# A change to a kernel

A Trainium2 kernel in Tile for eight cores. Each change is traced through the code before it is run; then its result is given, and at the end why.

## The inputs

From the reference program:

~~~python
kernel_name = 'mk_hybrid_d1_jaxref_r8_9868c2'
~~~

The reference program's inputs, by name, type and shape, before any split over the cores:

~~~text
L0_attn_a_x: bfloat16 [2, 1024, 128]
L0_attn_a_W_query: bfloat16 [128, 128]
L0_attn_a_W_key: bfloat16 [128, 128]
L0_attn_a_W_value: bfloat16 [128, 128]
L0_attn_a_W_proj: bfloat16 [128, 128]
L0_attn_a_b_proj: bfloat16 [128]
L0_attn_b_in_proj_w: bfloat16 [384, 128]
L0_attn_b_in_proj_b: bfloat16 [384]
L0_attn_b_out_w: bfloat16 [128, 128]
L0_attn_b_out_b: bfloat16 [128]
L0_ffn_Wr: bfloat16 [8, 128]
L0_ffn_br: bfloat16 [8]
L0_ffn_Wl1: bfloat16 [8, 128, 512]
L0_ffn_bl1: bfloat16 [8, 512]
L0_ffn_Wl2: bfloat16 [8, 256, 128]
L0_ffn_bl2: bfloat16 [8, 128]
L0_ffn_biases_N: bfloat16 [8]
~~~

## The kernel

This version passes the check below. Lines that stand in the diff are not repeated here, as marked.

~~~python
import numpy as np
import ml_dtypes
# ... lines 3 to 10 stand in the diff
BIG = -1.0e30
P = 128
COMBOS = (
    ((0, 0, 0, 4),),
    ((1, 0, 0, 4),),
    ((2, 0, 1, 4), (6, 192, 3, 4)),
    ((3, 0, 1, 4), (7, 192, 3, 4)),
    ((4, 0, 2, 4), (5, 128, 2, 4)),
)
def input_shard_spec():
    return {"L0_attn_a_x": ("core_a", None, None)}
def _bf(a):
    return np.asarray(a, dtype=np.float32).astype(ml_dtypes.bfloat16)
def _tables():
    rows = np.zeros((8, 16, 1536), np.float32)
# ... lines 26 to 32 stand in the diff
        rows[pid, 2, :1024] = _bf(j).astype(np.float32)
        rows[pid, 3, :1024] = 1
        for s in range(4):
            rows[pid, 4 + s, :1024] = (j >= 32) & (wj // 4 == s) & (wj % 4 >= cc)
        rows[pid, 8, :1024] = 1
        q = np.arange(256)
        s_of, i_of = q // 64, q % 64
        pos = (32 + 64 * (4 * s_of + cc) + i_of) % 1024
        special = pos < 32
        rows[pid, 0, 1024:1280] = (pos // 8) * 8
        rows[pid, 1, 1024:1280] = pos % 8
        rows[pid, 2, 1024:1280] = _bf(pos).astype(np.float32)
        rows[pid, 3, 1024:1280] = 1
        rows[pid, 0, 1280:] = 1
        rows[pid, 1, 1280:] = (pos // 8) * 8
        rows[pid, 2, 1280:] = pos % 8
        for s in range(4):
            rows[pid, 3 + s, 1280:] = s_of == s
        rows[pid, 7, 1280:] = special
        for s in range(4):
            p, par = s // 2, s % 2
            kp = pos[s * 64:(s + 1) * 64][:, None]
            qp = pos[s * 64:(s + 1) * 64][None, :]
            bad = (kp > qp) | ((kp < 32) & (qp >= 32))
            mask[pid, par * 64:par * 64 + 64, p * 64:p * 64 + 64] = np.where(bad, BIG, 0.0)
    ksel = np.zeros((128, 128), np.float32)
    for r in range(4):
        for k in range(9):
            ksel[k, 32 * r + 16 + k] = 1
    qsel = np.zeros((4, 128, 128), np.float32)
    for g in range(2):
        for e in range(2):
            for r in range(4):
                h = 8 * g + 2 * r + e
                slope = 2.0 ** (-8.0 * (h + 1) / 16)
                s1 = float(_bf(slope))
                s2 = slope - s1
                c = 32 * r + 16
                m = qsel[2 * g + e]
                m[0, c + 0] = s1
                m[0, c + 1] = s1
                m[0, c + 2] = s2
                m[1, c + 3] = -s1
                m[2, c + 3] = -s1
                for s in range(4):
                    m[3 + s, c + 4 + s] = BIG
                m[7, c + 8] = BIG
    selt = np.zeros((128, 36), np.float32)
    for jj in range(4):
        for d in range(9):
            selt[32 * jj + d, 9 * jj + d] = 1
    consts = np.concatenate(
        [np.eye(128), ksel, qsel[0], qsel[1], qsel[2], qsel[3], selt], axis=1
    )
    emask = np.zeros((128, 2), np.float32)
    emask[:, 0] = (np.arange(128) % 32) < 16
    emask[:, 1] = (np.arange(128) % 32) >= 16
    return _bf(rows), _bf(mask), _bf(consts), np.concatenate([np.eye(128), emask], axis=1).astype(np.float32)
def kernel(tc, ins, outs):
    from contextlib import ExitStack
    with ExitStack() as st:
        _body(st, tc, ins, outs)
def _body(st, tc, ins, outs):
    nc = tc.nc
    out = outs[0]
    x = ins["L0_attn_a_x"]
    rows_np, mask_np, consts_np, cf_np = _tables()
    rows_d = nc.inline_tensor(rows_np, name="k_rows")
    mask_d = nc.inline_tensor(mask_np, name="k_mask")
    consts_d = nc.inline_tensor(consts_np, name="k_consts")
    cf_d = nc.inline_tensor(cf_np, name="k_cf")
    sb = st.enter_context(tc.sbuf_pool(name="sb", bufs=1))
    wk = st.enter_context(tc.sbuf_pool(name="wk", bufs=3))
    pp = st.enter_context(tc.psum_pool(name="pp", bufs=3))
    pa = st.enter_context(tc.psum_pool(name="pa", bufs=1))
    def T(shape, dt, name):
        return sb.tile(shape, dt, name=name)
# ... lines 110 to 119 stand in the diff
    x2v = x[0].rearrange("(p r) d -> r p d", p=2)
    nc.sync.dma_start(out=xo16[0:64], in_=x2v[bass.ds(cc * 64 + 32, 64)])
# ... lines 122 to 154 stand in the diff
    nc.gpsimd.dma_start(out=brr[:, 0:1], in_=ins["L0_ffn_br"][:].rearrange("(e o) -> e o", o=1))
    nc.gpsimd.dma_start(out=brr[:, 1:2], in_=ins["L0_ffn_biases_N"][:].rearrange("(e o) -> e o", o=1))
# ... lines 157 to 163 stand in the diff
    nc.gpsimd.dma_start(out=bo[:], in_=ins["L0_attn_b_out_b"][:].partition_broadcast(P))
    ident = cst[:, 0:128]
    ksel = cst[:, 128:256]
    selt = cst[:, 768:804]
    identf = cf[:, 0:128]
# ... lines 169 to 252 stand in the diff
    isq8 = float(1.0 / np.sqrt(8.0))
    def attn_pair(u, g):
        pts = []
        for t in range(2):
            ps = PS()
            pv = ps[:].rearrange("p (a e q) -> p a e q", a=2, e=2)
            for a in range(2):
                r = 2 * t + a
                for kb, c0, s0, s1 in COMBOS[u]:
                    w = 64 * (s1 - s0)
                    nc.tensor.matmul(pv[:, a, :, c0:c0 + w], lhsT=kT[32 * r:32 * r + 32, g, 128 * kb:128 * kb + 128],
                                     rhs=qT[32 * r:32 * r + 32, g, :, 64 * s0:64 * s1], start=True, stop=True,
                                     tile_position=(32 * r, 0))
            pt = wk.tile([P, 2, 2, 256], BF16, tag="pt%d" % t, name="pt")
            nc.scalar.activation(pt[:].rearrange("p a e q -> p (a e q)"), ps[:], AF.Exp, scale=isq8)
            pts.append(pt)
        return pts
    def pv_pair(u, g, pts):
        for t in range(2):
            for kb, c0, s0, s1 in COMBOS[u]:
                w = 64 * (s1 - s0)
                for a in range(2):
                    for e in range(2):
                        jj = 2 * a + e
                        h = 8 * g + 4 * t + jj
                        nc.tensor.matmul(acc[32 * jj:32 * jj + 9, 2 * g + t, 64 * s0:64 * s1], lhsT=va[:, kb, h, 0:9],
                                         rhs=pts[t][:, a, e, c0:c0 + w], start=False, stop=False,
                                         tile_position=(0, 32 * jj), skip_group_check=True)
    def diag_s():
        pts = []
        for t in range(2):
            ps = PS()
            pv = ps[:].rearrange("p (a g e s q) -> p a g e s q", a=2, g=2, e=2, s=2)
            for a in range(2):
                nc.tensor.matmul(ps[:, 512 * a:512 * a + 512].rearrange("p (n c) -> p n c", n=4), lhsT=ident,
                                 rhs=msk[:].unsqueeze(1).broadcast_to([P, 4, 128]), start=True, stop=False, skip_group_check=True)
            for a in range(2):
                r = 2 * t + a
                for s in range(4):
                    par, p = s % 2, s // 2
                    for g in range(2):
                        nc.tensor.matmul(pv[64 * par:64 * par + 64, a, g, :, p], lhsT=kO[32 * r:32 * r + 32, g, 64 * s:64 * s + 64],
                                         rhs=qT[32 * r:32 * r + 32, g, :, 64 * s:64 * s + 64], start=False, stop=True,
                                         tile_position=(32 * r, 64 * par), skip_group_check=True)
            pt = wk.tile([P, 2, 2, 2, 2, 64], BF16, tag="pt%d" % t, name="ptd")
            nc.scalar.activation(pt[:].rearrange("p a g e s q -> p (a g e s q)"), ps[:], AF.Exp, scale=isq8)
            pts.append(pt)
        return pts
    def diag_pv(pts):
        for t in range(2):
            for g in range(2):
                for s in range(4):
                    par, p = s % 2, s // 2
                    for a in range(2):
                        for e in range(2):
                            jj = 2 * a + e
                            h = 8 * g + 4 * t + jj
                            nc.tensor.matmul(acc[32 * jj:32 * jj + 9, 2 * g + t, 64 * s:64 * s + 64], lhsT=vo[:, par, p, h, 0:9],
                                             rhs=pts[t][:, a, g, e, p], start=False, stop=False,
                                             tile_position=(0, 32 * jj), skip_group_check=True)
    jobs = [("d", 0, 0)] + [("m", u, g) for u in (0, 1, 2, 3, 4) for g in range(2)]
    prev = None
    for kind, u, g in jobs + [None and 0 or ("end", 0, 0)]:
        cur = None
        if kind == "d":
            cur = (diag_pv, (diag_s(),))
        elif kind == "m":
            cur = (pv_pair, (u, g, attn_pair(u, g)))
# ... lines 321 to 328 stand in the diff
    for k in range(2):
        nc.vector.tensor_scalar(wr2[:, k], wr8[:], wrl[:], None, ALU.subtract)
    nc.vector.tensor_copy(wr2[:, 0, 127:128], brr[:, 0:1])
    nc.vector.tensor_tensor(wr2[:, 1, 127:128], brr[:, 0:1], brr[:, 1:2], ALU.add)
    ps = PS()
    for k in range(2):
        nc.tensor.transpose(ps[:, 8 * k:8 * k + 8], wr2[:, k], identf[0:8, 0:8])
    wrT = T([P, 16], F32, "wrT")
    nc.vector.tensor_copy(wrT[:], ps[:, 0:16])
    ps = PS(BF16)
# ... lines 339 to 349 stand in the diff
    cb = T([P, 128], F32, "cb")
    nc.vector.tensor_tensor(cb[:], ps[:, 0:128], bo[:], ALU.add)
    nc.vector.tensor_scalar(cb[:], cb[:], 2.0, None, ALU.mult)
    ctxT = T([P, 4, 256], BF16, "ctxT")
    nc.vector.tensor_copy(ctxT[:, 0:2], acc[:, 0:2])
    nc.scalar.copy(ctxT[:, 2:4], acc[:, 2:4])
    ps = PS()
    for qt in range(2):
        for fb in range(4):
            o = 512 * qt + 36 * fb
            nc.tensor.matmul(ps[:, o:o + 36], lhsT=ctxT[:, fb, 128 * qt:128 * qt + 128], rhs=selt, start=True, stop=True)
# ... lines 361 to 374 stand in the diff
    ps = PS()
# ... lines 376 to 399 stand in the diff
        nc.vector.tensor_copy(sc[:], ps[:, 512:544].rearrange("p (k b e) -> p k b e", k=2, b=2))
        m8 = T([P, 2, 8], F32, nm + "m8")
        mk = T([P, 2, 8], F32, nm + "mk")
# ... lines 403 to 409 stand in the diff
        nc.vector.tensor_tensor(ms[:], mk[:], sc[:, :, 0], ALU.mult)
        nc.vector.tensor_reduce(sm[:], ms[:], AX.X, ALU.add)
        nc.vector.scalar_tensor_tensor(dd[:], sm[:].unsqueeze(2).broadcast_to([P, 2, 8]), -0.5, sc[:, :, 0], ALU.mult, ALU.add)
# ... lines 413 to 423 stand in the diff
                for m in range(2):
# ... lines 425 to 442 stand in the diff
        gt = T([P, 8, 2, 256], BF16, nm + "gt")
        for e2 in range(4):
            ps = PS()
            for ee in range(2):
                for m in range(2):
                    c = 512 * ee + 256 * m
                    nc.tensor.matmul(ps[:, c:c + 256], lhsT=w1[:, 2 * e2 + ee, 256 + 128 * m:256 + 128 * m + 128], rhs=xe[:, 2 * e2 + ee], start=True, stop=True)
            nc.vector.tensor_tensor(gt[:, 2 * e2:2 * e2 + 2].rearrange("p e m q -> p (e m q)"), ps[:], sa[:, 2 * e2:2 * e2 + 2].rearrange("p e m q -> p (e m q)"), ALU.mult)
            for ee in range(2):
                e = 2 * e2 + ee
# ... lines 453 to 466 stand in the diff
    x3T = tposed(xh3, "x3T")
    ps = PS()
    nc.tensor.matmul(ps[:, 0:256], lhsT=wiT[:, 0], rhs=x3T[:], start=True, stop=True)
    nc.tensor.matmul(ps[:, 256:512], lhsT=wiT[:, 1], rhs=x3T[:], start=True, stop=True)
    for k in range(2):
        nc.tensor.matmul(ps[:, 512 + 128 * k:640 + 128 * k], lhsT=x3T[:, 128 * k:128 * k + 128], rhs=wiT[:, 2], start=True, stop=True)
    qb = T([P, 2, 256], BF16, "qb")
    for e in range(2):
        nc.vector.tensor_scalar(qb[:, e], ps[:, 0:256], bi[:, 0:1], cf[:, 128 + e:129 + e], ALU.add, ALU.mult)
    kb_ = T([P, 256], BF16, "kb_")
    nc.scalar.copy(kb_[:], ps[:, 256:512])
    vb = T([P, 2, 8, 17], BF16, "vb")
    nc.gpsimd.memset(vb[:, :, :, 16:17], 1.0)
    nc.scalar.copy(vb[:, :, :, 0:16], ps[:, 512:768].rearrange("p (k h d) -> p k h d", k=2, h=8))
    pb = []
    for t in range(2):
        ps = PS()
        pv = ps[:].rearrange("p (a c) -> p a c", a=2)[:, :, 0:256].rearrange("p a (e s q) -> p a e s q", e=2, s=2)
        for a in range(2):
            r = 2 * t + a
            for s in range(4):
                par, p = s % 2, s // 2
                nc.tensor.matmul(pv[64 * par:64 * par + 64, a, :, p], lhsT=kb_[32 * r:32 * r + 32, 64 * s:64 * s + 64],
                                 rhs=qb[32 * r:32 * r + 32, :, 64 * s:64 * s + 64], start=True, stop=True,
                                 tile_position=(32 * r, 64 * par))
        pt = T([P, 2, 2, 2, 64], BF16, "pb%d" % t)
        nc.scalar.activation(pt[:].rearrange("p a e s q -> p a (e s q)"), ps[:].rearrange("p (a c) -> p a c", a=2)[:, :, 0:256], AF.Exp, scale=0.25)
        pb.append(pt)
    ps = PS()
    ov = ps[:].rearrange("p (b c) -> p b c", b=2)[:, :, 0:272].rearrange("p b (k h d) -> p b k h d", k=2, h=8)
    for t in range(2):
        for a in range(2):
            for e in range(2):
                h = 4 * t + 2 * a + e
                for s in range(4):
                    par, p = s % 2, s // 2
                    lo = 64 * par
# ... lines 504 to 510 stand in the diff
        nc.vector.tensor_tensor(cb16[sl].rearrange("p k (h d) -> p k h d", h=8), ov[sl, par, :, :, 0:16],
                                rlb[sl].unsqueeze(3).broadcast_to([64, 2, 8, 16]), ALU.mult)
    cbT = tposed(cb16, "cbT")
    ps = PS()
    for k in range(2):
        nc.tensor.matmul(ps[:, 512 * k:512 * k + 128], lhsT=cbT[:, 128 * k:128 * k + 128], rhs=wiT[:, 3], start=True, stop=True)
    x4 = T([P, 2, 128], F32, "x4")
# ... lines 518 to 542 stand in the diff
~~~

## The check

Each version is built for the chip and then run in the instruction-level simulator with its race detector on. The run must end, and the outputs must be finite and agree with the reference within bounds. A version can fail by a data race, a semaphore race, a deadlock, NaN or inf, wrong values, a read of memory that it has not written, or a refusal by the build. The simulator fills memory that was never written with NaN and refuses most reads of bytes that still belong to an earlier tile. Tile gives a tile its slot at its first write; tiles of one tag take their slots in the order in which the code first writes them, while other ready work may be reordered; a deadlock over slots is found when the kernel is built. The race detector takes semaphore waits and drains, with what follows from them, as order. Queue order serves between TensorE's matmuls and transposes, except in the row-tile case below; on another engine it does not order a compute instruction's write after an earlier compute instruction's read, whatever the distance. It also counts as data races, when nothing orders them, two engines on one PSUM bank and 32-partition quadrant, reads included; two matmuls from different row tiles of one tiling mode into one bank and quadrant; and two Pool instructions in which different Q7 cores both read or both write the same 16 partitions, the cores being counted from each operand's start partition. A wait on an engine's compute instruction covers its earlier compute instructions. Most reads of SBUF or PSUM bytes last written under another tensor's name are refused, padding included.

## Change 1, to the kernel above

~~~diff
--- before.py
+++ after.py
@@ -3,8 +3,16 @@
 import concourse.bass as bass
 import concourse.tile as tile
 from concourse import mybir
+from concourse.libnrt import (
+    TRN2_NUM_CORES_PER_NODE,
+    PhysicalAddress,
+    get_dma_mask_from_physical,
+    logical_to_physical_core_id,
+)
+from concourse.kernels.custom_comms.operand import DstId, remote_transfer
 F32 = mybir.dt.float32
 BF16 = mybir.dt.bfloat16
+F16 = mybir.dt.float16
 AF = mybir.ActivationFunctionType
 ALU = mybir.AluOpType
 AX = mybir.AxisListType
@@ -26,7 +34,8 @@
     mask = np.zeros((8, 128, 128), np.float32)
     for pid in range(8):
         cc = pid % 4
-        j = np.arange(1024)
+        col = np.arange(1024)
+        j = 256 * (col // 256) + 2 * (col % 128) + (col // 128) % 2
         wj = (j - 32) // 64
         rows[pid, 0, :1024] = (j // 8) * 8
         rows[pid, 1, :1024] = j % 8
@@ -110,10 +119,6 @@
     def PS(dt=F32):
         return pp.tile([P, 1024 if dt == F32 else 2048], dt, tag="ps", name="ps")
     nc.scalar.preload_act_table_set("natural_log_exp_and_others")
-    xm = T([P, 8, 128], BF16, "xm")
-    xr = x[0].rearrange("(k p) d -> p k d", p=P)
-    nc.sync.dma_start(out=xm[:, 0:4], in_=xr[:, 0:4])
-    nc.scalar.dma_start(out=xm[:, 4:8], in_=xr[:, 4:8])
     pid = nc.sync.partition_id()
     cc = pid & 3
     xo16 = T([P, 2, 128], BF16, "xo16")
@@ -122,33 +127,39 @@
     nc.sync.dma_start(out=xo16[64:96], in_=x2v[bass.ds(cc * 64 + 288, 32)])
     nc.sync.dma_start(out=xo16[96:128, 0], in_=x[0, bass.ds(cc * 64 + 320, 32)])
     nc.sync.dma_start(out=xo16[96:128, 1], in_=x[0, bass.ds(((cc + 13) & 15) * 64, 32)])
+    xm = T([P, 8, 128], BF16, "xm")
+    xr = x[0].rearrange("(c p t) d -> p c t d", c=4, t=2)
     cst = T([P, 804], BF16, "cst")
+    wqkv = T([P, 3, 128], BF16, "wqkv")
+    rows = T([P, 1536], BF16, "rows")
+    nc.vector.memset(rows[:], 0.0)
+    nc.scalar.dma_start(out=wqkv[:, 0], in_=ins["L0_attn_a_W_query"][:, :])
     nc.scalar.dma_start(out=cst[:], in_=consts_d[:])
-    wqkv = T([P, 3, 128], BF16, "wqkv")
-    nc.scalar.dma_start(out=wqkv[:, 0], in_=ins["L0_attn_a_W_query"][:, :])
-    nc.scalar.dma_start(out=wqkv[:, 1], in_=ins["L0_attn_a_W_key"][:, :])
+    nc.gpsimd.dma_start(out=wqkv[:, 1], in_=ins["L0_attn_a_W_key"][:, :])
     nc.gpsimd.dma_start(out=wqkv[:, 2], in_=ins["L0_attn_a_W_value"][:, :])
-    rows = T([P, 1536], BF16, "rows")
-    nc.gpsimd.memset(rows[:], 0.0)
     nc.sync.dma_start(out=rows[0:16, :], in_=rows_d[bass.ds(pid, 1)].rearrange("o r c -> (o r) c"))
+    nc.scalar.dma_start(out=xm[:, 0:2], in_=xr[:, 0])
     msk = T([P, 128], BF16, "msk")
     nc.sync.dma_start(out=msk[:], in_=mask_d[bass.ds(pid, 1)].rearrange("o r c -> (o r) c"))
+    nc.sync.dma_start(out=xm[:, 2:4], in_=xr[:, 1])
+    nc.sync.dma_start(out=xm[:, 4:8].rearrange("p (c t) d -> p c t d", c=2), in_=xr[:, 2:4])
     cf = T([P, 130], F32, "cf")
     nc.sync.dma_start(out=cf[:], in_=cf_d[:])
-    wproj = T([P, 128], BF16, "wproj")
-    nc.gpsimd.dma_start(out=wproj[:], in_=ins["L0_attn_a_W_proj"][:, :])
+    wproj16 = T([P, 128], BF16, "wproj16")
+    nc.gpsimd.dma_start(out=wproj16[:], in_=ins["L0_attn_a_W_proj"][:, :])
     bproj = T([P, 128], BF16, "bproj")
     nc.gpsimd.dma_start(out=bproj[:], in_=ins["L0_attn_a_b_proj"][:].partition_broadcast(P))
-    w1 = T([P, 8, 512], BF16, "w1")
+    w1b = T([P, 8, 512], BF16, "w1b")
     W1 = ins["L0_ffn_Wl1"]
-    nc.sync.dma_start(out=w1[0:127], in_=W1[:, 0:127].rearrange("e d h -> d e h"))
-    nc.sync.dma_start(out=w1[127:128], in_=ins["L0_ffn_bl1"][:, :].rearrange("(o e) h -> o e h", o=1))
+    nc.sync.dma_start(out=w1b[0:127], in_=W1[:, 0:127].rearrange("e d h -> d e h"))
+    nc.sync.dma_start(out=w1b[127:128], in_=ins["L0_ffn_bl1"][:, :].rearrange("(o e) h -> o e h", o=1))
     w1r = T([P, 8, 512], BF16, "w1r")
+    nc.gpsimd.memset(w1r[96:128], 0.0)
     nc.sync.dma_start(out=w1r[0:127], in_=W1[:, 127].partition_broadcast(127))
     w2 = T([P, 8, 2, 128], BF16, "w2")
-    nc.gpsimd.dma_start(out=w2[:], in_=ins["L0_ffn_Wl2"][:, :, :].rearrange("e (m h) d -> h e m d", h=P))
-    bl2 = T([8, 128], BF16, "bl2")
-    nc.gpsimd.dma_start(out=bl2[:], in_=ins["L0_ffn_bl2"][:, :])
+    nc.sync.dma_start(out=w2[:], in_=ins["L0_ffn_Wl2"][:, :, :].rearrange("e (m h) d -> h e m d", h=P))
+    bl2b = T([8, 128], BF16, "bl2b")
+    nc.gpsimd.dma_start(out=bl2b[:], in_=ins["L0_ffn_bl2"][:, :])
     wr8 = T([8, 128], BF16, "wr8")
     nc.gpsimd.dma_start(out=wr8[:], in_=ins["L0_ffn_Wr"][:, :])
     brr = T([8, 2], BF16, "brr")
@@ -157,7 +168,7 @@
     wi = T([P, 3, 128], BF16, "wi")
     nc.gpsimd.dma_start(out=wi[:], in_=ins["L0_attn_b_in_proj_w"][:, :].rearrange("(t c) d -> c t d", t=3))
     bi16 = T([P, 3], BF16, "bi16")
-    nc.gpsimd.dma_start(out=bi16[:], in_=ins["L0_attn_b_in_proj_b"][:].rearrange("(t c) -> c t", t=3), )
+    nc.gpsimd.dma_start(out=bi16[:], in_=ins["L0_attn_b_in_proj_b"][:].rearrange("(t c) -> c t", t=3))
     wo = T([P, 128], BF16, "wo")
     nc.gpsimd.dma_start(out=wo[:], in_=ins["L0_attn_b_out_w"][:, :])
     bo = T([P, 128], BF16, "bo")
@@ -169,84 +180,92 @@
     def qsel(g, e):
         o = 256 + 128 * (2 * g + e)
         return cst[:, o:o + 128]
-    epsb = T([P, 1], F32, "epsb")
-    nc.vector.memset(epsb[:], 1e-5)
+    nhalf = T([P, 4], F32, "nhalf")
+    nc.vector.memset(nhalf[:], -0.5)
     zz = T([P, 512], BF16, "zz")
     nc.gpsimd.memset(zz[:], 0.0)
-    wkp = T([P, 2, 4, 32], BF16, "wkp")
+    idh = T([P, 128], F16, "idh")
+    nc.vector.tensor_copy(idh[:], ident)
+    wqp = T([P, 2, 2, 4, 32], F16, "wqp")
+    nc.gpsimd.memset(wqp[:], 0.0)
+    wkp = T([P, 2, 4, 32], F16, "wkp")
     nc.gpsimd.memset(wkp[:], 0.0)
-    nc.gpsimd.tensor_copy(wkp[:, :, :, 0:16], wqkv[:, 1].rearrange("p (g r c) -> p g r c", g=2, r=4))
-    wqp = T([P, 2, 2, 4, 32], BF16, "wqp")
-    nc.gpsimd.memset(wqp[:], 0.0)
     wq_v = wqkv[:, 0].rearrange("p (g r e c) -> p g r e c", g=2, r=4, e=2)
     for e in range(2):
         nc.gpsimd.tensor_copy(wqp[:, :, e, :, 8 * e:8 * e + 8], wq_v[:, :, :, e])
-    va = T([P, 8, 16, 16], BF16, "va")
-    nc.gpsimd.memset(va[:, :, :, 8:9], 1.0)
+    nc.gpsimd.tensor_copy(wkp[:, :, :, 0:16], wqkv[:, 1].rearrange("p (g r c) -> p g r c", g=2, r=4))
+    wv = T([P, 128], F16, "wv")
+    nc.gpsimd.tensor_copy(wv[:], wqkv[:, 2])
     vo = T([P, 2, 2, 16, 16], BF16, "vo")
     nc.gpsimd.memset(vo[:], 0.0)
     nc.gpsimd.memset(vo[0:64, 0, :, :, 8:9], 1.0)
     nc.gpsimd.memset(vo[64:128, 1, :, :, 8:9], 1.0)
+    va = T([P, 8, 16, 16], BF16, "va")
+    nc.gpsimd.memset(va[:, :, :, 8:9], 1.0)
     def ln_stats(xt, n, name):
         stats = T([P, n, 6], F32, name + "_st")
         mv = T([P, n, 2], F32, name + "_mv")
+        ve = T([P, n], F32, name + "_ve")
+        rstd = T([P, n], F32, name + "_rs")
         for i in range(n):
             nc.vector.bn_stats(stats[:, i], xt[:, i])
+        for i in range(n):
             nc.vector.bn_aggr(mv[:, i], stats[:, i])
-        rstd = T([P, n], F32, name + "_rs")
-        nc.scalar.activation(rstd[:], mv[:, :, 1], AF.Ln, bias=epsb[:], scale=1.0)
-        nc.scalar.activation(rstd[:], rstd[:], AF.Exp, scale=-0.5)
+        nc.vector.tensor_scalar(ve[:], mv[:, :, 1], 1e-5, None, ALU.add)
+        nc.gpsimd.tensor_tensor(rstd[:], ve[:], nhalf[:, 0:n], ALU.pow)
         return mv, rstd
     def norm(eng, o, i, mv, rstd, k):
         eng.tensor_scalar(o, i, mv[:, k, 0:1], rstd[:, k:k + 1], ALU.subtract, ALU.mult)
-    xh = T([P, 10, 128], BF16, "xh")
-    xT = T([P, 10, 128], BF16, "xT")
-    srcs = [(xo16, 0, 2, 8), (xm, 0, 4, 0), (xm, 4, 4, 4)]
-    for ii, (src, o, n, dst) in enumerate(srcs):
-        mv, rstd = ln_stats(src[:, o:o + n], n, "ln1%d" % ii)
-        ps = PS(BF16)
-        for k in range(n):
+    xh = T([P, 10, 128], F16, "xh")
+    xT = T([P, 10, 128], F16, "xT")
+    qT = T([P, 2, 2, 256], BF16, "qT")
+    kO = T([P, 2, 256], BF16, "kO")
+    kT = T([P, 2, 1024], BF16, "kT")
+    def PSH():
+        return pp.tile([P, 2048], F16, tag="ps", name="ps")
+    def lnT(src, o, dst, nm):
+        mv, rstd = ln_stats(src[:, o:o + 2], 2, nm)
+        ps = PSH()
+        for k in range(2):
             norm(nc.vector, xh[:, dst + k], src[:, o + k], mv, rstd, k)
-            nc.tensor.transpose(ps[:, 128 * k:128 * k + 128], xh[:, dst + k], ident)
-        nc.vector.tensor_copy(xT[:, dst:dst + n], ps[:, 0:128 * n].rearrange("p (k q) -> p k q", k=n))
-    xo = T([P, 2, 128], F32, "xo")
-    for k in range(2):
-        nc.gpsimd.tensor_tensor(xo[:, k], xo16[:, k], bproj[:], ALU.add)
-    qT = T([P, 2, 2, 256], BF16, "qT")
+            nc.tensor.transpose(ps[:, 128 * k:128 * k + 128], xh[:, dst + k], idh[:])
+        nc.vector.tensor_copy(xT[:, dst:dst + 2].rearrange("p k q -> p (k q)"), ps[:, 0:256])
+        return xT[:, dst:dst + 2].rearrange("p k q -> p (k q)")
+    xTo = lnT(xo16, 0, 8, "lno")
     ps = PS()
     for g in range(2):
         for e in range(2):
             o = ps[:, 512 * g + 256 * e:512 * g + 256 * e + 256]
-            nc.tensor.matmul(o, lhsT=wqp[:, g, e].rearrange("p r c -> p (r c)"), rhs=xT[:, 8:10].rearrange("p k q -> p (k q)"), start=True, stop=False)
-            nc.tensor.matmul(o, lhsT=qsel(g, e), rhs=rows[:, 1280:1536], start=False, stop=True)
+            nc.tensor.matmul(o, lhsT=qsel(g, e), rhs=rows[:, 1280:1536], start=True, stop=False)
+            nc.tensor.matmul(o, lhsT=wqp[:, g, e].rearrange("p r c -> p (r c)"), rhs=xTo, start=False, stop=True)
     nc.scalar.copy(qT[:].rearrange("p g e q -> p (g e q)"), ps[:])
-    kO = T([P, 2, 256], BF16, "kO")
     ps = PS()
     for g in range(2):
-        o = ps[:, 512 * g:512 * g + 256]
-        nc.tensor.matmul(o, lhsT=wkp[:, g].rearrange("p r c -> p (r c)"), rhs=xT[:, 8:10].rearrange("p k q -> p (k q)"), start=True, stop=False)
-        nc.tensor.matmul(o, lhsT=ksel, rhs=rows[:, 1024:1280], start=False, stop=True)
-        for k in range(1):
-            pass
-    for k in range(2):
-        nc.tensor.matmul(ps[:, 512 * k + 256:512 * k + 384], lhsT=xT[:, 8 + k], rhs=wqkv[:, 2], start=True, stop=True)
-    psv = ps[:].rearrange("p (g c) -> p g c", g=2)
-    nc.vector.tensor_copy(kO[:], psv[:, :, 0:256])
+        o = ps[:, 256 * g:256 * g + 256]
+        nc.tensor.matmul(o, lhsT=ksel, rhs=rows[:, 1024:1280], start=True, stop=False)
+        nc.tensor.matmul(o, lhsT=wkp[:, g].rearrange("p r c -> p (r c)"), rhs=xTo, start=False, stop=True)
+    for k in range(2):
+        nc.tensor.matmul(ps[:, 512 + 128 * k:640 + 128 * k], lhsT=xT[:, 8 + k], rhs=wv[:], start=True, stop=True)
+    nc.vector.tensor_copy(kO[:].rearrange("p g q -> p (g q)"), ps[:, 0:512])
     for par in range(2):
         nc.vector.tensor_copy(vo[64 * par:64 * par + 64, par, :, :, 0:8],
-                              psv[64 * par:64 * par + 64, :, 256:384].rearrange("p k (h d) -> p k h d", h=16))
-    kT = T([P, 2, 1024], BF16, "kT")
-    for hf in range(2):
+                              ps[64 * par:64 * par + 64, 512:768].rearrange("p (k h d) -> p k h d", k=2, h=16))
+    for c in range(4):
+        xTc = lnT(xm, 2 * c, 2 * c, "ln%d" % c)
         ps = PS()
         for g in range(2):
-            o = ps[:, 512 * g:512 * g + 512]
-            nc.tensor.matmul(o, lhsT=wkp[:, g].rearrange("p r c -> p (r c)"), rhs=xT[:, 4 * hf:4 * hf + 4].rearrange("p k q -> p (k q)"), start=True, stop=False)
-            nc.tensor.matmul(o, lhsT=ksel, rhs=rows[:, 512 * hf:512 * hf + 512], start=False, stop=True)
-        nc.scalar.copy(kT[:, :, 512 * hf:512 * hf + 512], ps[:].rearrange("p (g c) -> p g c", g=2))
-        ps = PS()
-        for k in range(4):
-            nc.tensor.matmul(ps[:, 128 * k:128 * k + 128], lhsT=xT[:, 4 * hf + k], rhs=wqkv[:, 2], start=True, stop=True)
-        nc.vector.tensor_copy(va[:, 4 * hf:4 * hf + 4, :, 0:8], ps[:, 0:512].rearrange("p (k h d) -> p k h d", k=4, h=16))
+            o = ps[:, 256 * g:256 * g + 256]
+            nc.tensor.matmul(o, lhsT=ksel, rhs=rows[:, 256 * c:256 * c + 256], start=True, stop=False)
+            nc.tensor.matmul(o, lhsT=wkp[:, g].rearrange("p r c -> p (r c)"), rhs=xTc, start=False, stop=True)
+        for k in range(2):
+            nc.tensor.matmul(ps[:, 512 + 128 * k:640 + 128 * k], lhsT=xT[:, 2 * c + k], rhs=wv[:], start=True, stop=True)
+        nc.vector.tensor_copy(kT[:, :, 256 * c:256 * c + 256], ps[:, 0:512].rearrange("p (g q) -> p g q", g=2))
+        nc.vector.tensor_copy(va[:, 2 * c:2 * c + 2, :, 0:8], ps[:, 512:768].rearrange("p (k h d) -> p k h d", k=2, h=16))
+    xo = T([P, 2, 128], F32, "xo")
+    for k in range(2):
+        nc.gpsimd.tensor_tensor(xo[:, k], xo16[:, k], bproj[:], ALU.add)
+    wproj = T([P, 128], F16, "wproj")
+    nc.gpsimd.tensor_copy(wproj[:], wproj16[:])
     acc = pa.tile([P, 4, 256], F32, tag="acc", name="acc")
     for b in range(2):
         nc.tensor.matmul(acc[:, 2 * b:2 * b + 2].rearrange("p f q -> p (f q)"), lhsT=zz[:, 0:128], rhs=zz[:], start=True, stop=False, skip_group_check=True)
@@ -321,8 +340,11 @@
         if prev is not None:
             prev[0](*prev[1])
         prev = cur
-    nc.vector.tensor_tensor(w1[0:127, 0:4], w1[0:127, 0:4], w1r[0:127, 0:4], ALU.subtract)
-    nc.vector.tensor_tensor(w1[0:127, 4:8], w1[0:127, 4:8], w1r[0:127, 4:8], ALU.subtract)
+    w1 = T([P, 8, 512], F16, "w1")
+    for i in range(4):
+        nc.vector.tensor_tensor(w1[:, 2 * i:2 * i + 2], w1b[:, 2 * i:2 * i + 2], w1r[:, 2 * i:2 * i + 2], ALU.subtract)
+    bl2 = T([8, 128], F16, "bl2")
+    nc.vector.tensor_copy(bl2[:], bl2b[:])
     wr2 = T([8, 2, 128], F32, "wr2")
     wrl = T([8, 1], F32, "wrl")
     nc.vector.tensor_copy(wrl[:], wr8[:, 127:128])
@@ -339,11 +361,11 @@
     for k in range(3):
         nc.tensor.transpose(ps[:, 128 * k:128 * k + 128], wi[:, k], ident)
     nc.tensor.transpose(ps[:, 384:512], wo[:], ident)
-    wiT = T([P, 4, 128], BF16, "wiT")
+    wiT = T([P, 4, 128], F16, "wiT")
     nc.vector.tensor_copy(wiT[:].rearrange("p k c -> p (k c)"), ps[:, 0:512])
     bi = T([P, 3], F32, "bi")
     nc.vector.tensor_copy(bi[:], bi16[:])
-    bvb = T([P, 128], BF16, "bvb")
+    bvb = T([P, 128], F16, "bvb")
     nc.vector.tensor_scalar(bvb[:], zz[:, 0:128], bi[:, 2:3], None, ALU.add)
     ps = PS()
     nc.tensor.matmul(ps[:, 0:128], lhsT=bvb[:], rhs=wiT[:, 3], start=True, stop=True)
@@ -361,14 +383,14 @@
     cv = ps[:].rearrange("p (k c) -> p k c", k=2)[:, :, 0:144].rearrange("p k (h d) -> p k h d", d=9)
     rl = T([P, 2, 16], F32, "rl")
     nc.vector.reciprocal(rl[:], cv[:, :, :, 8])
-    cn = T([P, 2, 128], BF16, "cn")
+    cn = T([P, 2, 128], F16, "cn")
     nc.vector.tensor_tensor(cn[:].rearrange("p k (h d) -> p k h d", d=8), cv[:, :, :, 0:8],
                             rl[:].unsqueeze(3).broadcast_to([P, 2, 16, 8]), ALU.mult)
     def tposed(src, name):
-        ps = PS(BF16)
-        for k in range(2):
-            nc.tensor.transpose(ps[:, 128 * k:128 * k + 128], src[:, k], ident)
-        o = T([P, 256], BF16, name)
+        ps = PSH()
+        for k in range(2):
+            nc.tensor.transpose(ps[:, 128 * k:128 * k + 128], src[:, k], idh[:])
+        o = T([P, 256], F16, name)
         nc.vector.tensor_copy(o[:], ps[:, 0:256])
         return o
     cnT = tposed(cn, "cnT")
@@ -376,24 +398,22 @@
     x2 = T([P, 2, 128], F32, "x2")
     for k in range(2):
         nc.tensor.matmul(ps[:, 512 * k:512 * k + 128], lhsT=cnT[:, 128 * k:128 * k + 128], rhs=wproj[:], start=True, stop=True)
-    nc.vector.tensor_tensor(x2[:], xo[:], ps[:].rearrange("p (k c) -> p k c", k=2)[:, :, 0:128], ALU.add)
+    for k in range(2):
+        nc.vector.tensor_tensor(x2[:, k], xo[:, k], ps[:, 512 * k:512 * k + 128], ALU.add)
     def ffn(xin, nm, dst):
         mv, rstd = ln_stats(xin, 2, nm)
         nc.scalar.preload_act_table_set("silu_and_others")
-        xb = T([P, 2, 128], BF16, nm + "xb")
         xf = T([P, 2, 128], F32, nm + "xf")
-        nc.gpsimd.memset(xb[:, :, 127:128], 1.0)
         nc.gpsimd.memset(xf[:, :, 127:128], 1.0)
-        for k in range(2):
-            norm(nc.vector, xb[:, k, 0:127], xin[:, k, 0:127], mv, rstd, k)
-        for k in range(2):
-            norm(nc.gpsimd, xf[:, k, 0:127], xin[:, k, 0:127], mv, rstd, k)
-        xbT = tposed(xb, nm + "xbT")
+        norm(nc.vector, xf[:, 0, 0:127], xin[:, 0, 0:127], mv, rstd, 0)
+        norm(nc.gpsimd, xf[:, 1, 0:127], xin[:, 1, 0:127], mv, rstd, 1)
         ps = PS()
         for k in range(2):
             nc.tensor.transpose(ps[:, 128 * k:128 * k + 128], xf[:, k], identf)
         xfT = T([P, 256], F32, nm + "xfT")
         nc.vector.tensor_copy(xfT[:], ps[:, 0:256])
+        xbT = T([P, 256], F16, nm + "xbT")
+        nc.scalar.copy(xbT[:], ps[:, 0:256])
         for k in range(2):
             nc.tensor.matmul(ps[:, 512 + 16 * k:512 + 16 * k + 16], lhsT=xfT[:, 128 * k:128 * k + 128], rhs=wrT[:], start=True, stop=True)
         sc = T([P, 2, 2, 8], F32, nm + "sc")
@@ -403,7 +423,7 @@
         ms = T([P, 2, 8], F32, nm + "ms")
         sm = T([P, 2], F32, nm + "sm")
         dd = T([P, 2, 8], F32, nm + "dd")
-        ew = T([P, 2, 8], BF16, nm + "ew")
+        ew = T([P, 2, 8], F16, nm + "ew")
         for k in range(2):
             nc.vector.max(m8[:, k], sc[:, k, 1])
         nc.vector.tensor_tensor(mk[:], sc[:, :, 1], m8[:, :, 1:2].broadcast_to([P, 2, 8]), ALU.is_ge)
@@ -413,11 +433,7 @@
         nc.scalar.activation(dd[:], dd[:], AF.Tanh)
         nc.vector.tensor_scalar(mk[:], mk[:], 0.5, None, ALU.mult)
         nc.vector.scalar_tensor_tensor(ew[:], dd[:], 1.0, mk[:], ALU.add, ALU.mult)
-        dg = T([P, 2, 8, 128], BF16, nm + "dg")
-        for k in range(2):
-            nc.vector.tensor_tensor(dg[:, k], ident.unsqueeze(1).broadcast_to([P, 8, 128]),
-                                    ew[:, k].unsqueeze(2).broadcast_to([P, 8, 128]), ALU.mult)
-        sa = T([P, 8, 2, 256], BF16, nm + "sa")
+        sa = T([P, 8, 2, 256], F32, nm + "sa")
         for e2 in range(4):
             ps = PS()
             for ee in range(2):
@@ -425,18 +441,26 @@
                     c = 512 * ee + 256 * m
                     nc.tensor.matmul(ps[:, c:c + 256], lhsT=w1[:, 2 * e2 + ee, 128 * m:128 * m + 128], rhs=xbT[:], start=True, stop=True)
             nc.scalar.activation(sa[:, 2 * e2:2 * e2 + 2].rearrange("p e m q -> p (e m q)"), ps[:], AF.Silu)
-        xe = T([P, 8, 256], BF16, nm + "xe")
+        xe = T([P, 8, 256], F16, nm + "xe")
+        ewx = T([P, 4, 256], F16, nm + "ewx")
         for e4 in range(2):
             ps = PS()
-            for k in range(2):
-                nc.tensor.matmul(ps[:, 512 * k:512 * k + 512], lhsT=xb[:, k], rhs=dg[:, k, 4 * e4:4 * e4 + 4].rearrange("p e q -> p (e q)"), start=True, stop=True)
-            eng = nc.scalar.copy if e4 == 0 else nc.vector.tensor_copy
-            eng(xe[:, 4 * e4:4 * e4 + 4].rearrange("p e (k q) -> p k e q", k=2), ps[:].rearrange("p (k e q) -> p k e q", k=2, e=4))
-        ps = PS(BF16)
-        for k in range(2):
-            nc.tensor.transpose(ps[0:8, 128 * k:128 * k + 128], ew[:, k], ident)
-        ewT = T([8, 256], BF16, nm + "ewT")
-        nc.vector.tensor_copy(ewT[:], ps[0:8, 0:256])
+            for e in range(4):
+                for k in range(2):
+                    nc.tensor.matmul(ps[:, 256 * e + 128 * k:256 * e + 128 * k + 128],
+                                     lhsT=ew[:, k, 4 * e4 + e:4 * e4 + e + 1].broadcast_to([P, P]), rhs=idh[:], start=True, stop=True)
+            pv = ps[:].rearrange("p (e q) -> p e q", e=4)
+            xb4 = xbT[:].unsqueeze(1).broadcast_to([P, 4, 256])
+            if e4 == 0:
+                nc.vector.tensor_tensor(xe[:, 0:4], pv, xb4, ALU.mult)
+            else:
+                nc.scalar.copy(ewx[:], pv)
+                nc.vector.tensor_tensor(xe[:, 4:8], ewx[:], xb4, ALU.mult)
+        ps = PSH()
+        for k in range(2):
+            nc.tensor.transpose(ps[0:8, 128 * k:128 * k + 128], ew[:, k], idh[:])
+        ewT = T([8, 256], F16, nm + "ewT")
+        nc.scalar.copy(ewT[:], ps[0:8, 0:256])
         y = pa.tile([P, 2, 512], F32, tag="acc", name="y")
         for k in range(2):
             nc.tensor.matmul(y[:, k, 0:128], lhsT=ewT[:, 128 * k:128 * k + 128], rhs=bl2[:], start=True, stop=False, skip_group_check=True)
@@ -453,14 +477,15 @@
                 for m in range(2):
                     for k in range(2):
                         nc.tensor.matmul(y[:, k, 0:128], lhsT=gt[:, e, m, 128 * k:128 * k + 128], rhs=w2[:, e, m], start=False, stop=(e == 7 and m == 1), skip_group_check=True)
-        nc.vector.tensor_tensor(dst[:], xin[:], y[:, :, 0:128], ALU.add)
+        for k in range(2):
+            nc.vector.tensor_tensor(dst[:, k], xin[:, k], y[:, k, 0:128], ALU.add)
     x3 = T([P, 2, 128], F32, "x3")
     ffn(x2, "f1", x3)
     nc.scalar.preload_act_table_set("natural_log_exp_and_others")
     mv, rstd = ln_stats(x3, 2, "ln3")
-    xh3 = T([P, 2, 128], BF16, "xh3")
-    for k in range(2):
-        norm(nc.vector, xh3[:, k], x3[:, k], mv, rstd, k)
+    xh3 = T([P, 2, 128], F16, "xh3")
+    norm(nc.vector, xh3[:, 0], x3[:, 0], mv, rstd, 0)
+    norm(nc.gpsimd, xh3[:, 1], x3[:, 1], mv, rstd, 1)
     x3c = T([P, 2, 128], F32, "x3c")
     for k in range(2):
         nc.gpsimd.tensor_tensor(x3c[:, k], x3[:, k], cb[:], ALU.add)
@@ -504,7 +529,7 @@
                     nc.tensor.matmul(ov[lo:lo + 64, par, p, h], lhsT=pb[t][lo:lo + 64, a, e, p], rhs=vb[lo:lo + 64, p, h],
                                      start=True, stop=True, tile_position=(lo, lo))
     rlb = T([P, 2, 8], F32, "rlb")
-    cb16 = T([P, 2, 128], BF16, "cb16")
+    cb16 = T([P, 2, 128], F16, "cb16")
     for par in range(2):
         sl = slice(64 * par, 64 * par + 64)
         nc.vector.reciprocal(rlb[sl], ov[sl, par, :, :, 16])
@@ -518,25 +543,28 @@
     nc.vector.scalar_tensor_tensor(x4[:], ps[:].rearrange("p (k c) -> p k c", k=2)[:, :, 0:128], 2.0, x3c[:], ALU.mult, ALU.add)
     mine = T([P, 2, 128], BF16, "mine")
     ffn(x4, "f2", mine)
-    every = T([P, 8, 2, 128], BF16, "every")
-    with tc.collective(replica_groups=[list(range(8))], shared_outs=[every[:]], sems=1) as col:
-        (recv,) = col.sems
-        col.remote_dma_broadcast_einops(every[:].rearrange("p r k d -> p r (k d)"), mine[:].rearrange("p k d -> p (k d)"), remote_sem=recv, repeat="R p f -> S p R f")
-        col.wait_inc(recv, 16, acquire=[every[:]])
-    n = 0
-    engs = [nc.sync, nc.scalar]
-    ev = every[:].rearrange("p (b c) k d -> p b c k d", b=2)
-    for b in range(2):
-        for p in range(2):
-            for par in range(2):
-                r0 = 32 + 512 * p + 256 * par
-                lo = 64 * par
-                if p == 1 and par == 1:
-                    parts = [(0, 3, 0, 64, r0), (3, 4, 0, 32, 992), (3, 4, 32, 64, 0)]
-                else:
-                    parts = [(0, 4, 0, 64, r0)]
-                for c0, c1, i0, i1, row in parts:
-                    cnt = c1 - c0
-                    o = out[b, row:row + (i1 - i0) * cnt].rearrange("(c i) d -> i c d", c=cnt)
-                    engs[n % 2].dma_start(out=o, in_=ev[lo + i0:lo + i1, b, c0:c1, p])
-                    n += 1
+    every = nc.dram_tensor("every", [2, 1024, 128], BF16)
+    NODE = TRN2_NUM_CORES_PER_NODE
+    phys = [[logical_to_physical_core_id(lg, par, trn_type="TRN2") for lg in range(NODE)] for par in range(2)]
+    ev = every[:, :, :].rearrange("b (p r) d -> b r p d", p=2)
+    with tc.collective(replica_groups=[list(range(8))], shared_outs=[every[:, :, :]], sems=1) as col:
+        for arm in tc.SwitchCoreId([mybir.EngineType.Pool], n=2 * NODE):
+            ph = phys[arm.node_id_4 & 1]
+            rank = arm.logical % 8
+            base = (arm.logical % NODE) - rank
+            masks = [get_dma_mask_from_physical(ph[base + r], ph[base]) for r in range(8)]
+            to = PhysicalAddress.from_phys(ph[base])
+            b, c = rank // 4, rank % 4
+            r0, r1 = 32 + 64 * c, 288 + 64 * c
+            moves = [(mine[0:64], ev[b, r0:r0 + 64])]
+            if c < 3:
+                moves.append((mine[64:128], ev[b, r1:r1 + 64]))
+            else:
+                moves.append((mine[64:96], ev[b, r1:r1 + 32]))
+                moves.append((mine[96:128, 0], every[b, r1 + 32:r1 + 64]))
+                moves.append((mine[96:128, 1], every[b, 0:32]))
+            pieces = [([s_], [bass.Dst(d_, rid=to.rid, pnc=to.pnc, write_sem=col.sems[0].sem)]) for s_, d_ in moves]
+            col.remote_dma_fused([bass.RemoteDMATransfer(dma_engine_mask=masks[rank], pieces=pieces)])
+            if rank == 0:
+                col.wait_inc(col.sems[0], sum(bin(m).count("1") for m in masks), acquire=[every[:, :, :]])
+    nc.sync.dma_start(out=out[:, :, :].rearrange("b (q s) d -> (b q) (s d)", s=16), in_=every[:, :, :].rearrange("b (q s) d -> (b q) (s d)", s=16))
~~~

### Trace

1. The hunks, in order.
 - Imports: core-id helpers, `DstId`, `remote_transfer`, and `F16`.
 - `_tables`: key columns permuted through `j`.
 - Loads: `xm` in three DMAs with `xr` as `"(c p t) d -> p c t d"`; `rows` memset moves to VectorE; `w1b`, `bl2b`, `wproj16` become staging tiles; `w1r[96:128]` gets a memset.
 - LN: `rstd` by `ALU.pow` on Pool with `nhalf`; `epsb` gone.
 - Projection: `F16` tiles, `PSH()` in tag `ps`, four chunks of 256 keys, alibi matmuls issued first.
 - Middle: `w1` in F16 from a 128-partition subtract; `bl2`, `wiT`, `bvb`, `cn` in F16.
 - FFN: `dg` removed; `ew` is broadcast through TensorE; `sa` becomes F32.
 - Tail: `every` becomes a DRAM tensor, filled by `remote_dma_fused` towards rank 0; one output DMA.

2. Does the key permutation agree in `xm`, `rows` and `va`? `xm[:, 2c+t]` at partition p holds token 256c + 2p + t. Its column is 256c + 128t + p. The table gives `256 * (col // 256) + 2 * (col % 128) + (col // 128) % 2`, the same token. Column 0 gives 0, column 128 gives 1, column 1023 gives 768+254+1 = 1023. `va[:, 2*c:2*c+2]` uses `xT[:, 2*c+k]`, so value block and key block agree.

3. Do `COMBOS` still cover the needed keys? Blocks 2c and 2c+1 now both span tokens 256c to 256c+255. Both are listed for s from c to 4: (0, 1: 0..4), (2, 3: 1..4), (4, 5: 2..4), (6, 7: 3..4). Tokens 256c to 256c+31 have wj//4 = c-1 and wj%4 = 3, so for s = c-1 the test `wj % 4 >= cc` masks them for every cc. Omitting that pair loses nothing. The remaining keys of chunk c have wj//4 = c, masked by the table for s = c where `wj % 4 >= cc`. The sets are right.

4. Do the reordered accumulation groups destroy each other? In the q tile, `o = ps[:, 512*g+256*e ...]` puts e=0 and e=1 in one bank. The first matmul, `lhsT=qsel(g, e)`, does not depend on `xTo`, so e=1's `start=True` could look ready before e=0's `wqp` matmul. If hoisted, it would clear e=0's bits and the next write would overwrite the alibi terms. The Trainium skill's PSUM page states that hazard. Tile, however, keeps queue order for two TensorE accesses to one bank of a tensor, so the program order stands: qsel e0, wqp e0, qsel e1, wqp e1. Each group ends before the next start. The same holds for kO and each chunk (g=0 columns 0:256, g=1 columns 256:512; V in 512:768, the second bank). Only completed data sits under a later clear, and bits alone are cleared.

5. Dtypes of matmul pairs. `wqp`, `wkp`, `wv` F16 with `xT` F16; `qsel`, `ksel` BF16 with `rows` BF16; `cnT`/`wproj`, `x3T`/`wiT`, `cbT`/`wiT`, `bvb`/`wiT`, `ewT`/`bl2`, `w1`/`xbT` all F16; `gt`/`w2` BF16. The 1e30 masks stay in BF16 and fp32, never F16. The F16 transposes write PSUM with 128 contiguous elements, an even count, so the paired-slot writing lands in place.

6. PSUM space. `PSH` is 2048 × 2 B = 4 KiB, the same two banks as `PS`. Three slots make six banks, `acc`/`y` two more: eight. In `lnT` the transpose writes the slot and the copy reads it before the projection tile of the same tag; three slots do not form a cycle.

7. Is the weight row 127 defined? `w1r[96:128]` is zeroed, then DMA writes `[0:127]`; the overlap on 96..126 is a tracked write after write. Row 127 stays zero. `w1b[127:128]` holds the bias, so `w1` row 127 is bias minus zero. All four two-expert slices are written before `ffn`.

8. New LN. `ve` is var + 1e-5, written by VectorE; Pool raises it to `nhalf[:, 0:n]`, n = 2, inside the four columns memset. All operands are SBUF, so Pool's lack of PSUM access is not touched. The skill does not say whether Pool takes `pow`; this remains a small risk.

9. The ew broadcast. `lhsT=ew[:, k, j:j+1].broadcast_to([P, P])` with `rhs=idh` gives out[m, n] = ew[n] on each partition m. Then `xe = ew * xbT`, including row 127, where `xf` is 1, so the bias is scaled too. Columns 256e + 128k run from 0 to 1023 and each matmul stays in one bank. VectorE has one PSUM input for e4=0; for e4=1 ScalarE evacuates into `ewx` first. Both shapes are [P, 4, 256].

10. Two readers of one bank: `xfT` on VectorE and `xbT` on ScalarE both read `ps[:, 0:256]`. Tile serialises a same-bank pair of engines within a tensor. The score matmuls write from column 512, the other bank. `xf` is filled by VectorE (k=0), Pool (k=1) and Pool's memset of column 127: disjoint bytes. The transposes follow all three.

11. SBUF. Per FFN: `sa` 16 KiB, `gt` 8, `xe` 4, `ewx` 2, and about 4 of small tiles, near 34 KiB, twice. Weights, constants and attention tiles add roughly 70 KiB and `wk` 12. That is about 150 KiB against 208.

12. Output indices. Partition 64·par + i, slot p holds row 32 + 512p + 256par + 64c + i. `ev[b, r, p]` is row 512p + r. r0 = 32+64c matches par 0; r1 = 288+64c matches par 1. For c = 3, r1 = 480: 32 rows reach 511, then `every[b, 512:544]` takes slot 0 and `every[b, 0:32]` slot 1 (1024 wrapped). All 1024 rows of both batches are covered once.

13. Semaphore count. Rank 0 waits for the sum of the eight masks' bits. Each core issues one fused transfer, but with two to four pieces each naming `write_sem`. If every piece incremented, the wait could pass early. A single increment per engine of a fused transfer fits the count; the printed lines do not settle it.

14. Who fills `every` on ranks 1 to 7? `to` is `ph[base]` for all arms, so only rank 0's copy is written, and only rank 0 executes `wait_inc`. The final `nc.sync.dma_start(out=out..., in_=every...)` runs on all cores, copying unwritten DRAM on seven of them. On rank 0, `acquire=[every[:, :, :]]` orders the read. Whether the other cores' `out` is compared is not in the printed lines; the kernel declares only `input_shard_spec`, and a full-size output gathered at the group's first core fits a result taken from that core.

15. Weighing. The arithmetic, indices, banks and dtypes close. The riskiest new access is the output DMA's read of `every`: on rank 0 it is closed by `col.wait_inc(..., acquire=[every[:, :, :]])`, on the other ranks it is closed only if their outputs are not compared. Behind it come the increments per piece and Pool's `pow`. The forecast is a pass, with NaN on other ranks as the main alternative.

Verdict before the run: it passes the check (chance of passing: 62 in 100).

### Result

The version produced NaN or inf.

~~~text
concourse.bass_interp.WorkerFailure: Worker process crashed during simulation: 7 (exit code 1)
Worker 7 raised bass_rust.NonfiniteError: every has 262144 nan elements, 100%
~~~

## Trying a fix

Step 14 found it: worker 7 reads its own `every`, whose 262144 elements (2·1024·128, 100%) no core writes, because every arm sends to `ph[base]`. The new output DMA must run only where data lands, in rank 0's arm after `wait_inc`; this keeps the gather.

~~~diff
--- before.py
+++ after.py
@@ -568,3 +568,3 @@
             if rank == 0:
                 col.wait_inc(col.sems[0], sum(bin(m).count("1") for m in masks), acquire=[every[:, :, :]])
-    nc.sync.dma_start(out=out[:, :, :].rearrange("b (q s) d -> (b q) (s d)", s=16), in_=every[:, :, :].rearrange("b (q s) d -> (b q) (s d)", s=16))
+                nc.gpsimd.dma_start(out=out[:, :, :].rearrange("b (q s) d -> (b q) (s d)", s=16), in_=every[:, :, :].rearrange("b (q s) d -> (b q) (s d)", s=16))
~~~

Ranks 1 to 7 no longer read `every`, and rank 0's read inside the arm waits for the announced count. The switch covers Pool only, so the DMA moves to Pool's queue. The main risk is that the other ranks' `out`, now unwritten, is compared too; then the data must reach every rank. Increments per piece may also differ from the mask sum. A pass is somewhat more likely than not. Chance of passing: 56 in 100.

The patched version passed the check.

The run confirms that confining the output DMA to rank 0's arm, behind its announced count, ends the NaN read; the patched version was not run on a chip. The patch cures the fault but leaves `out` unwritten on ranks 1 to 7, whose outputs the comparison likely does not use; the failing version gave those ranks no result either. Rank 0's arm is not the only possible cure: sending the data to every rank would also close the read. `ALU.pow` and the increments per piece were not tested alone.

## Why change 1 failed

The stated check decides the case: the simulator fills unwritten memory with NaN, and each core has its own `every`. A wait, or an announced count padded at the join, fills no bytes. Before change 1, `col.remote_dma_broadcast_einops` filled `every` on every core.

On a chip only the checker objects: rank 0's result is unaffected, and the other ranks copy whatever their HBM held.

The trace in hindsight. Step 14 reached the place: "copying unwritten DRAM on seven of them". It then turned to whether those outputs are compared, and step 15 closed the read "only if their outputs are not compared". The stated check needs no comparison: the read itself of NaN-filled memory ended the run. The printed `to = PhysicalAddress.from_phys(ph[base])`, beside a final DMA outside the arms, was enough to forecast NaN on seven cores.

Step 14 also says "only rank 0 executes `wait_inc`". The call executes nothing and only announces a count; in the failing version the join pads the other arms up to rank 0's count, so their final reads wait for that count too, although the padding brings no data.

Step 13 left the increments per piece open; the same lines stand in the patched version, so they are no fault under this check. Pool's `ALU.pow` from step 8 also remains there and passes; that settles nothing about the chip.

To carry over. When a broadcast to all cores becomes a gather to one, check on each core who writes the destination before any read left outside the per-core arms. Do not excuse such a read because its output may go unused, since the simulator checks the read itself.
